# A change to a kernel

A Trainium2 kernel in raw Bass for eight cores. Each change is traced through the code before it is run; then its result is given, and at the end why.

## The inputs

From the reference program:

~~~python
kernel_name = 'mk_decoder_postln_d2_seqx_r8_5637a0'
~~~

The reference program's inputs, by name, type and shape, before any split over the cores:

~~~text
x: float32 [32, 64, 128]
ctx_1024: float32 [32, 64, 128]
mask_BxS2_bf1: bool [32, 64]
L0_attn_Wq: float32 [128, 128]
L0_attn_bq: float32 [128]
L0_attn_Wk: float32 [128, 128]
L0_attn_bk: float32 [128]
L0_attn_Wv: float32 [128, 128]
L0_attn_bv: float32 [128]
L0_xattn_Wq: float32 [128, 128]
L0_xattn_bq: float32 [128]
L0_xattn_Wk: float32 [128, 128]
L0_xattn_bk: float32 [128]
L0_xattn_Wv: float32 [128, 128]
L0_xattn_bv: float32 [128]
L0_xattn_Wo: float32 [128, 128]
L0_xattn_bo: float32 [128]
L0_ffn_Wq: float32 [128, 128]
L0_ffn_bq: float32 [128]
L0_ffn_Wk: float32 [128, 128]
L0_ffn_bk: float32 [128]
L0_ffn_Wv: float32 [128, 128]
L0_ffn_bv: float32 [128]
L0_ffn_Wo: float32 [128, 128]
L0_ffn_bo: float32 [128]
L0_ffn_Wg: float32 [128, 8]
L0_ffn_bg: float32 [8]
L0_ffn_W1: float32 [8, 128, 512]
L0_ffn_b1: float32 [8, 512]
L0_ffn_W2: float32 [8, 512, 128]
L0_ffn_b2: float32 [8, 128]
L1_attn_w_qkv: float32 [128, 384]
L1_attn_b_qkv: float32 [384]
L1_attn_w_out: float32 [128, 128]
L1_attn_b_out: float32 [128]
L1_xattn_Wq: float32 [128, 128]
L1_xattn_bq: float32 [128]
L1_xattn_Wk: float32 [128, 128]
L1_xattn_bk: float32 [128]
L1_xattn_Wv: float32 [128, 128]
L1_xattn_bv: float32 [128]
L1_xattn_Wo: float32 [128, 128]
L1_xattn_bo: float32 [128]
L1_xattn_g0: float32 [128]
L1_xattn_b0: float32 [128]
L1_xattn_g1: float32 [128]
L1_xattn_b1: float32 [128]
L1_ffn_router_w: float32 [8, 128]
L1_ffn_w_gate: float32 [8, 256, 128]
L1_ffn_w_up: float32 [8, 256, 128]
L1_ffn_w_down: float32 [8, 128, 256]
~~~

## The kernel

This version passes the check below. Parts that the changes do not touch are left out, as marked.

~~~python
from contextlib import ExitStack
import concourse.bass as bass
from concourse import mybir
F32 = mybir.dt.float32
F16 = mybir.dt.float16
BF16 = mybir.dt.bfloat16
U8 = mybir.dt.uint8
ALU = mybir.AluOpType
ACT = mybir.ActivationFunctionType
AX = mybir.AxisListType.X
P = 128
D = 128
SEQ = 64
BATCH = 32
CORES = 8
CORE_SEQS = BATCH // CORES
TOKENS = CORE_SEQS * SEQ
TILES = TOKENS // P
PAIR = P // SEQ
HEADS = 16
HD = D // HEADS
GROUPS = 4
GH = HEADS // GROUPS
HALF = HEADS // 2 * SEQ
VW = HD + 1
E = 8
D0 = 512 // P
F1 = 256 // P
INNER = (D0, F1)
BANK = 512
RING = 4
HIDDEN = 6
BIASES, BIASED = 8, 3
LAG = 4
EPS = 1e-5
MHA_SCALE = float(HD) ** -0.5
ONE_SCALE = float(D) ** -0.5
ROPE_SCALE = 0.125
MASKED = -1e8
ATT = [["0q", "0k", "0v", "row 0v"],
# ... lines 41 to 44 left out
def att_width(name):
    return E if "gate" in name else D
W_OF = {}
W_PARTS = [0]
# ... lines 49 to 54 left out
W_ATT = W_PARTS[-1]
# ... lines 56 to 60 left out
W_MIX = W_DN1 + E * F1 * D
LOAD, PART = 2048, 512
COLS = ["0q", "0k", "0q partner", "0k partner", "m0k", "m2k", "m0q", "1q", "1k", "m1q", "m1k", "m2q", "m0v", "m1v"]
C_OF = {name: n for n, name in enumerate(COLS)}
C_B1 = len(COLS)
N_COLS = C_B1 + E * D0
K_ID, K_ROPE, K_BLOCK, K_GROUP = 0, P, P + SEQ, P + SEQ + GH
K_SIGN = K_GROUP + GROUPS
K_IOTA = K_SIGN + 1
K_ROPE_Q = K_IOTA + E
N_CONST = K_ROPE_Q + SEQ
H_X, H_CONST = 0, TOKENS
H_COLS = H_CONST + N_CONST
N_HEAD = H_COLS + N_COLS
CLOCK = {"start": (5, 0), "x0T": (1, 1), "v0": (2, 2), "o0": (1, 1), "v2ctx": (3, 3), "xT": (1, 1), "q": (1, 1), "m0.o": (0, 2),
# ... lines 76 to 78 left out
    def __init__(self, sem, steps, inc=1):
        self.sem, self.steps, self.inc, self.given = sem, list(steps), inc, 0
        self.value = {x: (n + 1) * inc for n, x in enumerate(self.steps)}
        assert len(self.value) == len(self.steps)
    def after(self, step):
        return self.sem, self.value[step]
    def done(self, step):
        assert self.steps[self.given] == step, (self.steps[self.given], step)
        self.given += 1
        return self.sem, self.inc
def tensor_steps():
    first = ["x0T", "qk0", "v0", "ctxT", "s0", "kctx", "pT0", "o0", "v2ctx"]
    heads = {m: [f"m{m}.xT", f"m{m}.q", f"m{m}.s0", f"m{m}.s1", f"m{m}.pT0", f"m{m}.pT1", f"m{m}.o", f"m{m}.oT", f"m{m}.w"]
             for m in range(3)}
    heads[1].insert(2, "m1.kv")
    heads[2].insert(2, "m2.qt")
    second = ["x2T", "qk1", "v1", "s1", "pT1", "o1", "w1", "zT", "g0", "gT", "gb"]
    return first + heads[0] + second + heads[1] + heads[2] + ["x6T", "g1"]
def q_by_scalar(m, i):
    return m == 1 or i == 1
def pt1_by_scalar(m, i):
    return m == 2 or i == 0
def scalar_steps(i):
    first = ["x0T", "ctxT", "p0", "k2", "pT0"]
    heads = {m: [f"m{m}.xT"] + [f"m{m}.q"] * q_by_scalar(m, i) + [f"m{m}.p0"] + ([f"m{m}.p1", f"m{m}.pt0"] if i else [f"m{m}.pt0", f"m{m}.p1"]) + [f"m{m}.pt1"] * pt1_by_scalar(m, i)
             + [f"m{m}.oT"] for m in range(3)}
    norm = {n: [f"{n}.ln", f"{n}.rstd"] for n in ("l0", "l1", "l2", "l3")}
    second = ["x2T", "q1", "p1", "pT1", "o1", "zT", "z16", "g0", "gT"]
    return (first + norm["l0"] + heads[0] + norm["l1"] + second + norm["l2"] + heads[1] + norm["l3"] + heads[2]
            + ["gelu", "x16", "x6T"])
def vector_steps(i):
    def norm(n, pool=False, affine=False):
        return [f"{n}.stats", f"{n}.var"] + [f"{n}.ve"] * pool + [f"{n}.a"] * affine + [n]
    first = ["q0", "k0", "v0", "nm0", "k0ctx", "vctx", "rec0", "y0"]
    heads = {m: [f"m{m}.q"] * (not q_by_scalar(m, i)) + ["m1.kbd", "m1.v"] * (m == 1) + ["m2.qt"] * (m == 2)
             + [f"m{m}.mx0", f"m{m}.sc0", f"m{m}.mx1", f"m{m}.sc1"] + [f"m{m}.pt1"] * (not pt1_by_scalar(m, i))
             + [f"m{m}.den", f"m{m}.o"] + ["m2.oq"] * (m == 2) for m in range(3)}
    second = ["k1", "v1", "xb", "nm1", "rec1", "z", "z16", "gnm", "grec", "gates0", "yx", "yb"]
    return (first + norm("l0") + ["v2ctx"] + heads[0] + norm("l1") + second + norm("l2") + heads[1] + norm("l3")
            + heads[2] + norm("la", True, True) + ["m2.shift", "m2.y"] + norm("lb", True, True) + norm("l4", True)
            + ["x16"] + norm("l5", True))
def pool_steps():
    return ["k0", "k2", "la", "lb", "l4", "l5"]
def build(nc, t):
    ctx = ExitStack()
    with ctx:
        def sb(name, shape, dt=F32):
            return ctx.enter_context(nc.sbuf_tensor(name, shape, dt))
        def sem(name):
            return ctx.enter_context(nc.semaphore(name))
# ... lines 129 to 138 left out
        idle = sb("idle", [P, BANK], F16)
        kmask8 = sb("kmask8", [P, TOKENS], U8)
        kmask = sb("kmask", [P, TILES, P])
        ctx_low = sb("ctx_low", [P, TILES, P])
# ... lines 143 to 165 left out
        rden = sb("rden", [P, TILES, HEADS])
        sm = sb("sm", [P, TILES, 4])
        stats = sb("stats", [P, TILES, 6])
        mv = sb("mv", [P, TILES, 2])
        ve = sb("ve", [P, TILES, 1])
        rstd = sb("rstd", [P, TILES, 1])
        ge = sb("ge", [P, TILES, E])
        gates = sb("gates", [P, 2, TILES, E])
        gatesT = sb("gatesT", [E, TILES, P])
        gw = sb("gw", [P, 12, TILES, E])
        gm = sb("gm", [P, 8, TILES])
        x16 = sb("x16", [P, 2, 2, TOKENS], F16)
        h32 = sb("h32", [P, HIDDEN, TOKENS])
        h16 = sb("h16", [P, HIDDEN, 2, TOKENS], F16)
        banks = {x: [ctx.enter_context(nc.psum_tensor(f"bank_{x}{i}", [P, BANK], F32)) for i in range(TILES)] for x in "abcx"}
        head_in, ctx_in = sem("head_in"), sem("ctx_in")
        watt_in = [sem(f"watt_in{n}") for n in range(len(W_PARTS) - 1)]
        mask_in, b2_in, stored = sem("mask_in"), sem("b2_in"), sem("stored")
        loads = [0, 2, 1, 3] + list(range(W_GA1 // LOAD, W_MIX // LOAD))
        parts = [x for e in range(E) for x in (W_UP0 // PART + e, W_DN0 // PART + e)] + list(range(W_GA1 // PART, W_MIX // PART))
        wmix32_in = [sem(f"wmix32_in{n}") for n in loads]
        wmix_hi_in = [sem(f"wmix_hi_in{n}") for n in loads]
        filled, rotated, masked, idle_filled = sem("filled"), sem("rotated"), sem("masked"), sem("idle_filled")
        wmix_lo = Signal(sem("wmix_lo"), parts)
        pe_did = [Signal(sem(f"tensor_did{i}"), tensor_steps()) for i in range(TILES)]
        act_did = [Signal(sem(f"scalar_did{i}"), scalar_steps(i)) for i in range(TILES)]
        dve_did = [Signal(sem(f"vector_did{i}"), vector_steps(i)) for i in range(TILES)]
        pool_did = [Signal(sem(f"pool_did{i}"), pool_steps()) for i in range(TILES)]
        chunks = [(f, n) for f in range(2) for n in range(E * INNER[f])]
        experts = [(f, e) for f in range(2) for e in range(E)]
        by_vector = [(0, n) for n in range(0, E * D0, 2)] + [(1, n) for n in range(E * F1)]
        lo_by_vector = [(0, n) for n in range(3, E * D0, 4)]
        up_full = Signal(sem("up_full"), chunks)
        silu_done = Signal(sem("silu_done"), [c for c in chunks if c[0]])
        h32_by_vector = Signal(sem("hidden_by_vector"), by_vector)
        h32_by_scalar = Signal(sem("hidden_by_scalar"), [c for c in chunks if c not in by_vector])
        hi_done = Signal(sem("hidden_hi"), chunks)
        lo_by_v = Signal(sem("hidden_lo_by_vector"), lo_by_vector)
        lo_by_pool = Signal(sem("hidden_lo_by_pool"), [c for c in chunks if c not in lo_by_vector])
        h_used = Signal(sem("hidden_used"), [(f, n) for f, n in chunks if (n + 1) % INNER[f]])
        y_full = Signal(sem("y_full"), experts)
        y_read = Signal(sem("y_read"), experts)
        gate_link = Signal(sem("gate_link"), range(22))
        gate_tanh = sem("gate_tanh")
        block = ctx.enter_context(nc.Block())
        def h32_after(c):
            return (h32_by_vector if c in h32_by_vector.value else h32_by_scalar).after(c)
        def lo_after(c):
            return (lo_by_v if c in lo_by_v.value else lo_by_pool).after(c)
        def used_after(c):
            f, n = c
            return h_used.after(c) if c in h_used.value else y_full.after((f, n // INNER[f]))
        def lockstep(chain):
            live = [chain(i) for i in range(TILES)]
            while live:
                live = [c for c in live if next(c, "ended") != "ended"]
        xs = head[:, H_X:H_X + TOKENS].rearrange("p (t d) -> p t d", t=TILES)
        kc = head[:, H_CONST:H_CONST + N_CONST]
        cols = head[:, H_COLS:H_COLS + N_COLS]
        def weight(name):
            return watt[:, W_OF[name]:W_OF[name] + att_width(name)]
        def parity(ap, u):
            return ap.rearrange("p (j u i) -> p u j i", u=2, i=HD)[:, u]
        def row(name):
            return weight("row " + name)
        def col(name):
            return cols[:, C_OF[name]:C_OF[name] + 1]
        def at_bank(x, i, a=0, n=P):
            return banks[x][i][:, a:a + n]
        def scores(i, hb):
            return banks["ab"[hb]][i][:].rearrange("p (h k) -> p h k", k=SEQ)
        def attended(i):
            return at_bank("b", i, 0, HEADS * VW).rearrange("p (h w) -> p h w", h=HEADS)
        def up_bank(n):
            return banks["ab"[n % 2]][n % RING // 2]
        def y_bank(e):
            return banks["x"][e % 2][:, 0:TOKENS]
        def by_seq(ap):
            return ap.rearrange("p (s k) -> p s k", s=PAIR)
        def blocks(ap):
            return ap.unsqueeze(1).broadcast_to([P, GH, P])
# ... lines 247 to 264 left out
        def _(pe):
            mm = nc.tensor.matmul
            def transpose(out, src, n=P):
                return nc.tensor.transpose(out, src, kc[0:n, K_ID:K_ID + n])
            def prod3(out, left, right, first=True, last=True, check=False):
                mm(out, left(0), right(0), start=first, stop=False, skip_group_check=check)
                mm(out, left(0), right(1), start=False, stop=False, skip_group_check=check)
                return mm(out, left(1), right(0), start=False, stop=last, skip_group_check=check)
            def keep_clock(step, i, x="a"):
                for _ in range(CLOCK[step][i]):
                    mm(banks[x][i][:], idle[:, 0:P], idle[:], start=True, stop=True)
            def project(out, name, src):
                return mm(out, weight(name), src, start=True, stop=True)
            def with_bias(out, name):
                mm(out, first_row[:], row(name), start=True, stop=False)
            def project_tokens(out, src, name):
                return mm(out, src, weight(name), start=True, stop=True)
            def values_of(out, name, src):
                for b in range(PAIR):
                    for u in range(2):
                        last = mm(out[64 * u:64 * u + 64, b * 64:(b + 1) * 64], src[:, b * SEQ:(b + 1) * SEQ], parity(weight(name), u),
                                  start=True, stop=True)
                return last
            def single(i, a):
                pe.wait_ge(*act_did[i].after("x2T" if a else "x0T"))
                if a == 0:
                    pe.wait_ge(rotated, 1)
# ... lines 292 to 339 left out
            def mha(i, m, normed):
# ... lines 341 to 360 left out
                yield
                pe.wait_ge(*(act_did if q_by_scalar(m, i) else dve_did)[i].after(f"m{m}.q"))
                pe.wait_ge(*(dve_did[i].after("m1.kbd") if m == 1 else pool_did[i].after(f"k{m}")))
                for g in range(GROUPS):
                    for b in range(PAIR):
# ... lines 366 to 371 left out
                def transposed(hb):
                    pe.wait_ge(*act_did[i].after(f"m{m}.p{hb}"))
                    for j in range(4):
                        last = transpose(at_bank("ca"[hb], i, j * P), probs[:, i, hb, j * P:(j + 1) * P])
                    last.then_inc(*pe_did[i].done(f"m{m}.pT{hb}"))
                def attend(hb):
                    pe.wait_ge(*(dve_did if hb and not pt1_by_scalar(m, i) else act_did)[i].after(f"m{m}.pt{hb}"))
                    for j in range(4):
                        for b in range(PAIR):
                            last = mm(at_bank("b", i, (4 * hb + j) * 2 * VW, 2 * VW)[64 * b:64 * b + 64], pt[:, i, hb, j * P + b * SEQ:j * P + (b + 1) * SEQ],
                                      vpad[m][:, i, b, 4 * hb + j].rearrange("p u w -> p (u w)"), start=True, stop=True)
                    if hb == 1:
                        last.then_inc(*pe_did[i].done(f"m{m}.o"))
                        keep_clock(f"m{m}.o", i)
# ... lines 386 to 401 left out
                yield
                pe.wait_ge(*dve_did[i].after("la" if m == 2 else f"m{m}.o"))
                transpose(at_bank("c", i), zs[:, i] if m == 2 else os_[:, i].rearrange("p h d -> p (h d)")).then_inc(*pe_did[i].done(f"m{m}.oT"))
                keep_clock("oT", i)
                if m < 2:
# ... lines 407 to 437 left out
            def gate_biases(i):
                pe.wait_ge(*dve_did[i].after("gates0"))
                transpose(at_bank("c", i, 3 * P)[0:E], gates[:, 0, i]).then_inc(*pe_did[i].done("gT"))
                yield
            def add_gate_biases(i):
                pe.wait_ge(*act_did[i].after("gT"))
                pe.wait_ge(b2_in, 16)
                mm(at_bank("c", i), gatesT[:, i], b2[:], start=True, stop=True).then_inc(*pe_did[i].done("gb"))
                yield
            def before_mixture1(i):
                pe.wait_ge(watt_in[3], 16)
                yield from mha(i, 1, "l2")
                yield from mha(i, 2, "l3")
                if i == 0:
                    for step in ("m2.y", "lb"):
                        pe.wait_ge(*dve_did[i].after(step))
                        keep_clock(step, i)
                pe.wait_ge(*dve_did[i].after("l4"))
                transpose(at_bank("x", i), xs[:, i]).then_inc(*pe_did[i].done("x6T"))
                keep_clock("x6T", i)
                yield
            def gate_scores(i):
                pe.wait_ge(*act_did[i].after("x6T"))
                mm(at_bank("c", i, P, E), xT[:, i], weight("gate 1"), start=True, stop=True).then_inc(*pe_did[i].done("g1"))
                yield
            def mixture(f):
                inner, total = INNER[f], E * INNER[f]
                down = (W_DN0, W_DN1)[f]
                for i in range(TILES):
                    pe.wait_ge(*dve_did[i].after(("z16", "x16")[f]))
                if f:
                    lockstep(gate_scores)
                for n in range(total + LAG):
                    if n < total:
                        if n >= RING:
                            if f:
                                pe.wait_ge(*h32_by_vector.after((1, n - RING)))
                            else:
                                pe.wait_ge(*hi_done.after((0, n - RING)))
                                pe.wait_ge(*h32_after((0, n - RING)))
                        ups = (W_GA1, W_UP1) if f else (W_UP0,)
                        for k, first in enumerate(ups):
                            at = first + n * D
                            pe.wait_ge(*wmix_lo.after(at // PART))
                            last = prod3(up_bank(n)[:, k * TOKENS:(k + 1) * TOKENS], lambda h: wmix[:, h, at:at + D], lambda h: x16[:, f, h])
                        last.then_inc(*up_full.done((f, n)))
                    if f == 0 and n == BIASES:
                        lockstep(gate_biases)
                    if f == 0 and n == BIASES + 2:
                        lockstep(add_gate_biases)
                    if n >= LAG:
                        c = n - LAG
                        e = c // inner
                        if c % inner == 0 and e >= 2:
                            pe.wait_ge(*y_read.after((f, e - 2)))
                        at = down + c * D
                        pe.wait_ge(*wmix_lo.after(at // PART))
                        pe.wait_ge(*lo_after((f, c)))
                        for i in range(TILES):
                            last = prod3(y_bank(e)[:, i * P:(i + 1) * P], lambda h: h16[:, c % HIDDEN, h, i * P:(i + 1) * P], lambda h: wmix[:, h, at:at + D],
                                         first=c % inner == 0 and i == 0, last=c % inner == inner - 1, check=True)
                        if c % inner == inner - 1:
                            last.then_inc(*y_full.done((f, e)))
                            if f == 0 and e == E - 1:
                                for i in range(TILES):
                                    keep_clock("y", i)
                        else:
                            last.then_inc(*h_used.done((f, c)))
            lockstep(before_mixture0)
            mixture(0)
# ... lines 508 to 510 left out
        def _(act):
            go = nc.scalar.activation
            def copied(i, step, dst, src):
                act.wait_ge(*pe_did[i].after(step))
                go(dst, src, ACT.Copy).then_inc(*act_did[i].done(step))
            def norm(i, name):
                act.wait_ge(*dve_did[i].after(f"{name}.var"))
                go(ve[:, i], mv[:, i, 1:2], ACT.Ln, bias=eps[:]).then_inc(*act_did[i].done(f"{name}.ln"))
                act.wait_ge(*act_did[i].after(f"{name}.ln"))
                go(rstd[:, i], ve[:, i], ACT.Exp, scale=-0.5).then_inc(*act_did[i].done(f"{name}.rstd"))
                yield
            def softmax(i, a):
                act.wait_ge(*dve_did[i].after(f"nm{a}"))
                go(p1[:, i], at_bank("x", i, 3 * P, SEQ), ACT.Exp, bias=sm[:, i, 1:2],
                   accum_out=sm[:, i, 2:3]).then_inc(*act_did[i].done(f"p{a}"))
                yield
                if a == 0:
                    act.wait_ge(*pe_did[i].after("kctx"))
                    go(k2T[:, i], at_bank("c", i, P), ACT.Identity, bias=col("m2k")).then_inc(*act_did[i].done("k2"))
                copied(i, f"pT{a}", p1T[:, i], at_bank("a", i, 2 * P)[0:SEQ])
                yield
            def mha(i, m):
                copied(i, f"m{m}.xT", xT[:, i], at_bank("x", i))
                yield
                if q_by_scalar(m, i):
                    act.wait_ge(*pe_did[i].after(f"m{m}.q"))
                    for g in range(GROUPS):
                        at = slice(32 * g, 32 * g + 32)
                        last = go(qz[at, i, g], at_bank("x", i, P)[at], ACT.Identity, bias=col(f"m{m}q")[at])
                    last.then_inc(*act_did[i].done(f"m{m}.q"))
                yield
                def exp(hb):
                    act.wait_ge(*dve_did[i].after(f"m{m}.sc{hb}"))
                    go(probs[:, i, hb], probs[:, i, hb], ACT.Exp, scale=MHA_SCALE).then_inc(*act_did[i].done(f"m{m}.p{hb}"))
                exp(0)
                if i:
                    exp(1)
                    yield
                act.wait_ge(*pe_did[i].after(f"m{m}.pT0"))
                go(pt[:, i, 0], banks["c"][i][:], ACT.Copy).then_inc(*act_did[i].done(f"m{m}.pt0"))
                if i == 0:
                    exp(1)
                yield
                if pt1_by_scalar(m, i):
                    act.wait_ge(*pe_did[i].after(f"m{m}.pT1"))
                    go(pt[:, i, 1], banks["a"][i][:], ACT.Copy).then_inc(*act_did[i].done(f"m{m}.pt1"))
                    if m == 2 and i == TILES - 1:
                        nc.scalar.preload_act_table_set("gelu_and_others")
# ... lines 559 to 561 left out
                if m < 2:
                    act.wait_ge(*pe_did[i].after(f"m{m}.oT"))
                    go(oT[:, i], at_bank("c", i), ACT.Identity, bias=col(f"m{m}v")).then_inc(*act_did[i].done(f"m{m}.oT"))
                    yield
                else:
                    copied(i, f"m{m}.oT", oT[:, i], at_bank("c", i))
            def before_mixture0(i):
# ... lines 569 to 572 left out
                yield from softmax(i, 0)
                act.wait_ge(filled, 3)
                yield from norm(i, "l0")
                yield from mha(i, 0)
                yield from norm(i, "l1")
                copied(i, "x2T", xT[:, i], at_bank("x", i))
                yield
                act.wait_ge(*pe_did[i].after("qk1"))
                act.wait_ge(rotated, 3)
                go(qT[:, i], at_bank("x", i, P), ACT.Identity, bias=col("1q"), scale=ONE_SCALE).then_inc(*act_did[i].done("q1"))
                yield
                yield from softmax(i, 1)
                copied(i, "o1", oT[:, i], at_bank("x", i))
                yield
                copied(i, "zT", xT[:, i], at_bank("x", i))
                go(x16[:, 0, 0, i * P:(i + 1) * P], at_bank("x", i), ACT.Copy).then_inc(*act_did[i].done("z16"))
                yield
                act.wait_ge(*dve_did[i].after("gnm"))
                go(ge[:, i], at_bank("c", i, P, E), ACT.Exp, bias=sm[:, i, 1:2], accum_out=sm[:, i, 2:3]).then_inc(*act_did[i].done("g0"))
                yield
            def gate_biases(i):
                copied(i, "gT", gatesT[:, i], at_bank("c", i, 3 * P)[0:E])
                yield
            def before_mixture1(i):
                yield from norm(i, "l2")
                yield from mha(i, 1)
                yield from norm(i, "l3")
                yield from mha(i, 2)
                act.wait_ge(*pe_did[i].after("m2.w"))
                go(ys[:, i], at_bank("x", i, 2 * P), ACT.Gelu).then_inc(*act_did[i].done("gelu"))
                if i == TILES - 1:
                    nc.scalar.preload_act_table_set("silu_and_others")
                yield
                act.wait_ge(*pe_did[i].after("x6T"))
                go(x16[:, 1, 0, i * P:(i + 1) * P], at_bank("x", i), ACT.Copy).then_inc(*act_did[i].done("x16"))
                yield
                act.wait_ge(*dve_did[i].after("x16"))
                copied(i, "x6T", xT[:, i], at_bank("x", i))
                yield
            def mixture0():
                for n in range(E * D0):
                    c = (0, n)
                    bias = cols[:, C_B1 + n:C_B1 + n + 1]
                    act.wait_ge(*up_full.after(c))
                    if n >= HIDDEN:
                        act.wait_ge(*used_after((0, n - HIDDEN)))
                    go(h16[:, n % HIDDEN, 0], up_bank(n)[:, 0:TOKENS], ACT.Relu, bias=bias).then_inc(*hi_done.done(c))
                    if c in h32_by_scalar.value:
                        if n >= HIDDEN:
                            act.wait_ge(*lo_after((0, n - HIDDEN)))
                        go(h32[:, n % HIDDEN], up_bank(n)[:, 0:TOKENS], ACT.Relu, bias=bias).then_inc(*h32_by_scalar.done(c))
                    if n == BIASES:
                        lockstep(gate_biases)
            def mixture1():
                for n in range(E * F1 + 1):
                    if n < E * F1:
                        c = (1, n)
                        act.wait_ge(*up_full.after(c))
                        if n >= HIDDEN:
                            act.wait_ge(*lo_after((1, n - HIDDEN)))
                        go(h32[:, n % HIDDEN], up_bank(n)[:, 0:TOKENS], ACT.Silu).then_inc(*silu_done.done(c))
                    if n == 3:
                        act.wait_ge(*gate_link.after(12))
                        go(gw[:, 2:4], gw[:, 0:2], ACT.Tanh, scale=0.5).then_inc(gate_tanh, 1)
                    if n >= 1:
                        c = (1, n - 1)
                        act.wait_ge(*h32_by_vector.after(c))
                        if n - 1 >= HIDDEN:
                            act.wait_ge(*used_after((1, n - 1 - HIDDEN)))
                        go(h16[:, (n - 1) % HIDDEN, 0], h32[:, (n - 1) % HIDDEN], ACT.Copy).then_inc(*hi_done.done(c))
            def weights(n):
                at = slice(W_PARTS[n], W_PARTS[n + 1])
                act.dma_start(watt[:, at], t["watt"][:, at]).then_inc(watt_in[n], 16)
            weights(0)
            nc.scalar.preload_act_table_set("natural_log_exp_and_others")
            act.dma_start(kmask8[:], t["mask"]).then_inc(mask_in, 16)
            weights(2)
            weights(3)
            act.wait_ge(head_in, 16)
            lockstep(before_mixture0)
            mixture0()
# ... lines 654 to 656 left out
        def _(dve):
            v = nc.vector
            tt, stt = v.tensor_tensor, v.scalar_tensor_tensor
            def norm_stats(i, name, src):
                v.bn_stats(stats[:, i], src).then_inc(*dve_did[i].done(f"{name}.stats"))
                dve.wait_ge(*dve_did[i].after(f"{name}.stats"))
                v.bn_aggr(mv[:, i], stats[:, i]).then_inc(*dve_did[i].done(f"{name}.var"))
            def norm(i, name, src, pool=False, gain=None, shift=None, dst=None):
                dst = xs[:, i] if dst is None else dst
                norm_stats(i, name, src)
                if pool:
                    dve.wait_ge(*dve_did[i].after(f"{name}.var"))
                    v.tensor_scalar(ve[:, i], mv[:, i, 1:2], EPS, None, ALU.add).then_inc(*dve_did[i].done(f"{name}.ve"))
                if gain is not None:
                    dve.wait_ge(*dve_did[i].after(f"{name}.var"))
                    stt(zs[:, i], src, mv[:, i, 0:1], gain, ALU.subtract, ALU.mult).then_inc(*dve_did[i].done(f"{name}.a"))
                yield
                dve.wait_ge(*(pool_did[i].after(name) if pool else act_did[i].after(f"{name}.rstd")))
                if gain is None:
                    last = v.tensor_scalar(dst, src, mv[:, i, 0:1], rstd[:, i], ALU.subtract, ALU.mult)
                else:
                    dve.wait_ge(*dve_did[i].after(f"{name}.a"))
                    last = stt(dst, zs[:, i], rstd[:, i], shift, ALU.mult, ALU.add)
                last.then_inc(*dve_did[i].done(name))
                yield
            def place_values(i, m, src, step):
                for u in range(2):
                    at = slice(64 * u, 64 * u + 64)
                    last = v.tensor_copy(vpad[m][at, i, :, :, u, 0:HD], src[at].rearrange("p (b j d) -> p b j d", b=PAIR, d=HD))
                last.then_inc(*dve_did[i].done(step))
            def single(i, a):
                dve.wait_ge(*pe_did[i].after(f"qk{a}"))
                if a == 0:
                    for n, (x, dst) in enumerate((("q", qT), ("k", kT))):
                        rope = kc[:, (K_ROPE_Q, K_ROPE)[n]:(K_ROPE_Q, K_ROPE)[n] + SEQ].unsqueeze(1).broadcast_to([P, PAIR, SEQ])
                        stt(by_seq(dst[:, i]), by_seq(at_bank("xc"[n], i, (P, 0)[n])), col(f"0{x}"), rope, ALU.add, ALU.mult).then_inc(*dve_did[i].done(f"{x}0"))
                else:
                    v.tensor_scalar(kT[:, i], at_bank("c", i), col("1k"), None, ALU.add).then_inc(*dve_did[i].done("k1"))
                dve.wait_ge(*pe_did[i].after(f"v{a}"))
                tt(v1[:, i], at_bank("a", i, 0, PAIR * D)[0:SEQ].rearrange("p (b d) -> p b d", b=PAIR), row(f"{a}v")[0:SEQ].unsqueeze(1).broadcast_to([SEQ, PAIR, D]),
                   ALU.add).then_inc(*dve_did[i].done(f"v{a}"))
                if a:
                    tt(zs[:, i], xs[:, i], row("1o"), ALU.add).then_inc(*dve_did[i].done("xb"))
                yield
                dve.wait_ge(*pe_did[i].after(f"s{a}"))
# ... lines 702 to 711 left out
            def mask():
                seqs = (lambda ap: ap.rearrange("p t (s k) -> p (t s) k", s=PAIR))
                dve.wait_ge(mask_in, 16)
                v.tensor_copy(kmask[:].rearrange("p t k -> p (t k)"), kmask8[:]).then_inc(masked, 1)
                dve.wait_ge(masked, 1)
                v.reduce_max(seq_any[:], seqs(kmask[:]), AX).then_inc(masked, 1)
                dve.wait_ge(masked, 2)
                tt(seqs(ctx_low[:]), seqs(kmask[:]), seq_any[:].unsqueeze(2).broadcast_to([P, TILES * PAIR, SEQ]), ALU.subtract).then_inc(masked, 1)
                dve.wait_ge(masked, 3)
                v.tensor_scalar(amask[:], ctx_low[:], -MASKED / MHA_SCALE, None, ALU.mult).then_inc(masked, 1)
            def context(i):
                dve.wait_ge(masked, 4)
                dve.wait_ge(*pe_did[i].after("kctx"))
                stt(k0T[:, i], at_bank("b", i, P), col("m0k"), kmask[:, i], ALU.add, ALU.mult).then_inc(*dve_did[i].done("k0ctx"))
                dve.wait_ge(filled, 3)
                place_values(i, 0, at_bank("b", i, 2 * P), "vctx")
                yield
            def mha(i, m):
# ... lines 730 to 736 left out
                if m == 2:
                    dve.wait_ge(*pe_did[i].after("m2.qt"))
                    dve.wait_ge(rotated, 4)
                    tt(qt[:, i], at_bank("c", i), row("m2q"), ALU.add).then_inc(*dve_did[i].done("m2.qt"))
                yield
                for hb in range(2):
# ... lines 743 to 745 left out
                    tt(probs[:, i, hb].rearrange("p (h k) -> p h k", k=SEQ), scores(i, hb),
                       mx[:, i, hb].unsqueeze(2).broadcast_to([P, HEADS // 2, SEQ]), ALU.subtract).then_inc(*dve_did[i].done(f"m{m}.sc{hb}"))
                yield
                if not pt1_by_scalar(m, i):
# ... lines 750 to 755 left out
                dve.wait_ge(*dve_did[i].after(f"m{m}.den"))
                tt(os_[:, i], attended(i)[:, :, 0:HD], rden[:, i].unsqueeze(2).broadcast_to([P, HEADS, HD]), ALU.mult).then_inc(*dve_did[i].done(f"m{m}.o"))
                yield
            def residual(i, m, name):
                dve.wait_ge(*pe_did[i].after(f"m{m}.w"))
                yield from norm(i, name, at_bank("x", i, 2 * P))
            def before_mixture0(i):
# ... lines 763 to 777 left out
                at = slice(i * P, (i + 1) * P)
                tt(x16[:, 0, 1, at], at_bank("x", i), x16[:, 0, 0, at], ALU.subtract).then_inc(*dve_did[i].done("z16"))
                yield
                dve.wait_ge(*pe_did[i].after("g0"))
                v.reduce_max(sm[:, i, 1:2], at_bank("c", i, P, E), AX, negate=True).then_inc(*dve_did[i].done("gnm"))
                yield
            def gates0(i):
                dve.wait_ge(*act_did[i].after("g0"))
                v.reciprocal(sm[:, i, 3:4], sm[:, i, 2:3]).then_inc(*dve_did[i].done("grec"))
                dve.wait_ge(*dve_did[i].after("grec"))
                v.tensor_scalar(gates[:, 0, i], ge[:, i], sm[:, i, 3:4], None, ALU.mult).then_inc(*dve_did[i].done("gates0"))
                yield
            def residuals(i):
                tt(ys[:, i], zs[:, i], xs[:, i], ALU.add).then_inc(*dve_did[i].done("yx"))
                yield
            def add_biases(i):
                dve.wait_ge(*pe_did[i].after("gb"))
                dve.wait_ge(*y_read.after((0, BIASED - 1)))
                tt(ys[:, i], ys[:, i], at_bank("c", i), ALU.add).then_inc(*dve_did[i].done("yb"))
                yield
            def weigh(f, e):
                dve.wait_ge(*y_full.after((f, e)))
                if e == 0:
                    if f == 0:
                        for i in range(TILES):
                            dve.wait_ge(*dve_did[i].after("yx"))
                    else:
                        dve.wait_ge(*gate_link.after(21))
                else:
                    dve.wait_ge(*y_read.after((f, e - 1)))
                    if f == 0 and e == BIASED:
                        for i in range(TILES):
                            dve.wait_ge(*dve_did[i].after("yb"))
                for i in range(TILES):
                    src = xs if f and e == 0 else ys
                    dst = at_bank("c", i, 2 * P) if f == 0 and e == E - 1 else ys[:, i]
                    last = stt(dst, y_bank(e)[:, i * P:(i + 1) * P], gates[:, f, i, e:e + 1], src[:, i], ALU.mult, ALU.add)
                last.then_inc(*y_read.done((f, e)))
            def mixture0():
                inner = D0
                for n in range(E * D0 + LAG):
                    c = (0, n)
                    if n == 3:
                        lockstep(residuals)
                    if c in h32_by_vector.value:
                        bias = cols[:, C_B1 + n:C_B1 + n + 1]
                        dve.wait_ge(*hi_done.after(c))
                        if n >= HIDDEN:
                            dve.wait_ge(*lo_after((0, n - HIDDEN)))
                        v.tensor_scalar(h32[:, n % HIDDEN], up_bank(n)[:, 0:TOKENS], bias, 0.0, ALU.add, ALU.max).then_inc(*h32_by_vector.done(c))
                    if c in lo_by_v.value:
                        dve.wait_ge(*hi_done.after(c))
                        dve.wait_ge(*h32_after(c))
                        tt(h16[:, n % HIDDEN, 1], h32[:, n % HIDDEN], h16[:, n % HIDDEN, 0], ALU.subtract).then_inc(*lo_by_v.done(c))
                    if n >= LAG and (n - LAG) % inner == inner - 1:
                        weigh(0, (n - LAG) // inner)
                        if (n - LAG) // inner == BIASED - 1:
                            lockstep(add_biases)
            def gates1():
                t1, t2, one1, one2, lg, ab, k1, k2, masked, tmp = (gw[:, n] for n in (0, 1, 4, 5, 6, 7, 8, 9, 10, 11))
                tanhs, kept = gw[:, 2:4], gw[:, 8:10]
                m1, m2, c1, c2, r1, r2 = (gm[:, n] for n in (0, 1, 2, 3, 6, 7))
                iota = kc[:, K_IOTA:K_IOTA + E].unsqueeze(1).broadcast_to([P, TILES, E])
                def spread(ap):
                    return ap.unsqueeze(2).broadcast_to([P, TILES, E])
                def first_of(vals, top, c, onehot, n):
                    tt(onehot, vals, spread(top), ALU.is_equal).then_inc(*gate_link.done(n))
                    dve.wait_ge(*gate_link.after(n))
                    stt(tmp, onehot, -float(E), iota, ALU.mult, ALU.add).then_inc(*gate_link.done(n + 1))
                    dve.wait_ge(*gate_link.after(n + 1))
                    yield
                    v.tensor_reduce(c, tmp, AX, ALU.min).then_inc(*gate_link.done(n + 2))
                    dve.wait_ge(*gate_link.after(n + 2))
                    tt(onehot, tmp, spread(c), ALU.is_equal).then_inc(*gate_link.done(n + 3))
                    dve.wait_ge(*gate_link.after(n + 3))
                    yield
                for i in range(TILES):
                    dve.wait_ge(*pe_did[i].after("g1"))
                    last = v.tensor_copy(lg[:, i], at_bank("c", i, P, E))
                last.then_inc(*gate_link.done(0))
                dve.wait_ge(*gate_link.after(0))
                v.reduce_max(m1, lg, AX)
                stt(ab, lg, -1.0, lg, ALU.mult, ALU.max).then_inc(*gate_link.done(1))
                dve.wait_ge(*gate_link.after(1))
                yield
                yield from first_of(lg, m1, c1, one1, 2)
                tt(t1, lg, spread(m1), ALU.subtract)
                stt(masked, one1, -1e30, lg, ALU.mult, ALU.add).then_inc(*gate_link.done(6))
                dve.wait_ge(*gate_link.after(6))
                v.reduce_max(m2, masked, AX)
                tt(k1, ab, spread(m1), ALU.max).then_inc(*gate_link.done(7))
                dve.wait_ge(*gate_link.after(7))
                yield
                yield from first_of(masked, m2, c2, one2, 8)
                tt(t2, masked, spread(m2), ALU.subtract)
                tt(k2, ab, spread(m2), ALU.max).then_inc(*gate_link.done(12))
                dve.wait_ge(*gate_link.after(12))
                stt(k1, k1, -0.02, t1, ALU.mult, ALU.is_le)
# ... lines 876 to 883 left out
                v.reciprocal(gw[:, 10:12], gw[:, 10:12])
                tt(kept, kept, tanhs, ALU.mult).then_inc(*gate_link.done(15))
                dve.wait_ge(*gate_link.after(15))
                yield
                tt(kept, kept, gw[:, 10:12], ALU.mult).then_inc(*gate_link.done(16))
                dve.wait_ge(*gate_link.after(16))
                yield
# ... lines 891 to 895 left out
                yield
                tt(one1, one1, spread(r1), ALU.mult).then_inc(*gate_link.done(19))
                tt(one2, one2, spread(r2), ALU.mult).then_inc(*gate_link.done(20))
                dve.wait_ge(*gate_link.after(20))
                tt(gates[:, 1], one1, one2, ALU.add).then_inc(*gate_link.done(21))
                yield
            def mixture1():
                inner = F1
                gating = gates1()
                for _ in range(3):
                    next(gating)
                for n in range(E * F1 + LAG):
                    if n < E * F1:
                        c = (1, n)
                        dve.wait_ge(*silu_done.after(c))
                        tt(h32[:, n % HIDDEN], up_bank(n)[:, TOKENS:2 * TOKENS], h32[:, n % HIDDEN], ALU.mult).then_inc(*h32_by_vector.done(c))
                    for _ in range({0: 3, 1: 1, 3: 3, 4: 9}.get(n, 0)):
                        next(gating, None)
                    if n >= LAG and (n - LAG) % inner == inner - 1:
                        weigh(1, (n - LAG) // inner)
            def before_mixture1(i):
                if i == 0:
                    dve.wait_ge(watt_in[3], 16)
                    tt(row("m2q"), row("m2q"), row("m2v"), ALU.add).then_inc(rotated, 1)
                dve.wait_ge(*y_read.after((0, E - 1)))
                yield from norm(i, "l2", at_bank("c", i, 2 * P))
# ... lines 922 to 925 left out
                dve.wait_ge(*dve_did[i].after("m2.o"))
                tt(flat, flat, qt[:, i], ALU.add).then_inc(*dve_did[i].done("m2.oq"))
                dve.wait_ge(*dve_did[i].after("m2.oq"))
                yield from norm(i, "la", flat, pool=True, gain=row("g0"), shift=row("b0"), dst=zs[:, i])
                if i == 0:
                    yield
                tt(cs[:, i], xs[:, i], row("b1"), ALU.add).then_inc(*dve_did[i].done("m2.shift"))
                dve.wait_ge(*act_did[i].after("gelu"))
                tt(ys[:, i], ys[:, i], zs[:, i], ALU.add).then_inc(*dve_did[i].done("m2.y"))
                dve.wait_ge(*dve_did[i].after("m2.y"))
                yield from norm(i, "lb", ys[:, i], pool=True, gain=row("g1"), shift=cs[:, i], dst=ys[:, i])
                dve.wait_ge(*dve_did[i].after("lb"))
                yield from norm(i, "l4", ys[:, i], pool=True)
                dve.wait_ge(*act_did[i].after("x16"))
                at = slice(i * P, (i + 1) * P)
                tt(x16[:, 1, 1, at], at_bank("x", i), x16[:, 1, 0, at], ALU.subtract).then_inc(*dve_did[i].done("x16"))
                yield
            def leave(i):
                dve.wait_ge(*y_read.after((1, E - 1)))
                yield from norm(i, "l5", ys[:, i], pool=True)
            v.memset(idle[:], 0.0).then_inc(idle_filled, 1)
            dve.wait_ge(head_in, 16)
            at, partner = C_OF["0q"], C_OF["0q partner"]
            dve.wait_ge(watt_in[0], 16)
            old, new = (ap.rearrange("p (c two) -> p two c", two=2) for ap in (watt[:, 0:2 * D], rot[:]))
            tt(new[:, 0], old[:, 0], old[:, 1], ALU.subtract)
            tt(new[:, 1], old[:, 1], old[:, 0], ALU.add).then_inc(rotated, 1)
            stt(cols[:, at:at + 2], cols[:, partner:partner + 2], kc[:, K_SIGN:K_SIGN + 1], cols[:, at:at + 2], ALU.mult, ALU.add).then_inc(rotated, 1)
            v.tensor_scalar(col("1q"), col("1q"), ONE_SCALE, None, ALU.mult).then_inc(rotated, 1)
            dve.wait_ge(rotated, 3)
            lockstep(before_mixture0)
            lockstep(gates0)
            mixture0()
            lockstep(before_mixture1)
            mixture1()
            lockstep(leave)
        @block.gpsimd
        def _(pool):
            g = nc.gpsimd
            def split(n):
                at = slice(n * PART, (n + 1) * PART)
                pool.wait_ge(wmix32_in[n * PART // LOAD], 16)
                pool.wait_ge(wmix_hi_in[n * PART // LOAD], 16)
                g.tensor_tensor(wmix[:, 1, at], wmix32[:, at], wmix[:, 0, at], ALU.subtract).then_inc(*wmix_lo.done(n))
            def key_blocks(i, m):
                pool.wait_ge(*(act_did[i].after("k2") if m else dve_did[i].after("k0ctx")))
                g.tensor_tensor(kbd[m][:, i], blocks((k2T if m else k0T)[:, i]), block_mask, ALU.mult).then_inc(*pool_did[i].done(f"k{m}"))
            def power(i, name):
                pool.wait_ge(*dve_did[i].after(f"{name}.ve"))
                g.tensor_tensor(rstd[:, i], ve[:, i], half[:], ALU.pow).then_inc(*pool_did[i].done(name))
            def lo(f, n):
                c = (f, n)
                pool.wait_ge(*hi_done.after(c))
                pool.wait_ge(*h32_after(c))
                g.tensor_tensor(h16[:, n % HIDDEN, 1], h32[:, n % HIDDEN], h16[:, n % HIDDEN, 0], ALU.subtract).then_inc(*lo_by_pool.done(c))
            def load_hi(n):
                pool.dma_start(wmix[:, 0, n * LOAD:(n + 1) * LOAD], t["wmix"][:, n * LOAD:(n + 1) * LOAD]).then_inc(wmix_hi_in[n], 16)
            for m in range(3):
                g.memset(vpad[m][:].rearrange("p t b j u w -> p (t b j u w)"), 0.0)
            g.memset(qz[:].rearrange("p t g k -> p (t g k)"), 0.0)
            g.memset(eps[:], EPS)
            g.memset(half[:], -0.5)
            g.memset(first_row[:], 0.0)
            g.memset(first_row16[:], 0.0).then_inc(filled, 1)
            pool.wait_ge(filled, 1)
            for u in range(2):
                for m in range(3):
                    last = g.memset(vpad[m][64 * u:64 * u + 64, :, :, :, u, HD], 1.0)
                if u:
                    g.memset(first_row[0:1, :], 1.0)
                    last = g.memset(first_row16[0:1, :], 1.0)
                last.then_inc(filled, 1)
                pool.wait_ge(filled, u + 2)
            pool.wait_ge(head_in, 16)
            pool.wait_ge(watt_in[2], 16)
            first = W_GA1 // LOAD
            for n in loads[:first]:
                load_hi(n)
            for i in range(TILES):
                key_blocks(i, 0)
            for n in loads[first:]:
                load_hi(n)
            early = W_GA1 // PART
            for n in parts[:early]:
                split(n)
            for n in range(E * D0):
                if (0, n) in lo_by_pool.value:
                    lo(0, n)
# ... lines 1014 to 1017 left out
            for name in ("la", "lb", "l4"):
                for i in range(TILES):
                    power(i, name)
            for n in range(E * F1):
                lo(1, n)
            for i in range(TILES):
# ... lines 1024 to 1027 left out
def _arrays(inputs):
# ... lines 1029 to 1031 left out
    proj = {"0q": f["L0_attn_Wq"].T, "0k": f["L0_attn_Wk"].T, "0v": f["L0_attn_Wv"].T,
            "m1q": qkv[:, 0:D], "m1k": qkv[:, D:2 * D], "m1v": qkv[:, 2 * D:], "m1o": f["L1_attn_w_out"]}
    bias = {"0q": f["L0_attn_bq"], "0k": f["L0_attn_bk"], "0v": f["L0_attn_bv"],
            "m1q": bqkv[0:D], "m1k": bqkv[D:2 * D], "m1v": bqkv[2 * D:], "m1o": f["L1_attn_b_out"]}
    for x in "qkvo":
        proj[f"1{x}"], bias[f"1{x}"] = f[f"L0_ffn_W{x}"], f[f"L0_ffn_b{x}"]
        proj[f"m0{x}"], bias[f"m0{x}"] = f[f"L0_xattn_W{x}"].T, f[f"L0_xattn_b{x}"]
        proj[f"m2{x}"], bias[f"m2{x}"] = f[f"L1_xattn_W{x}"], f[f"L1_xattn_b{x}"]
    for x in ("g0", "b0", "g1", "b1"):
        bias[x] = f[f"L1_xattn_{x}"]
    partner = np.arange(D) ^ 1
    bias["0q partner"], bias["0k partner"] = bias["0q"][partner], bias["0k"][partner]
    bias["gate"] = f["L0_ffn_bg"]
    proj["gate 0"], proj["gate 1"] = f["L0_ffn_Wg"], f["L1_ffn_router_w"].T
    def att(name):
        return np.broadcast_to(bias[name[4:]][None], (P, att_width(name))) if name.startswith("row ") else proj[name]
    watt = np.concatenate([att(name) for part in ATT for name in part], axis=1)
    wmix = np.concatenate([
# ... lines 1050 to 1055 left out
    cols = np.concatenate([np.stack([bias[x] for x in COLS], 1), f["L0_ffn_b1"].reshape(E * D0, P).T], axis=1)
# ... lines 1057 to 1071 left out
    def by_tile(a):
        return a.reshape(TILES, P, D).transpose(1, 0, 2).reshape(P, TOKENS)
# ... lines 1074 to 1079 left out
def kernel(**inputs):
    import numpy as np
    import concourse.bacc as bacc
    from concourse.bass_utils import run_bass_kernel_spmd
    nc = bacc.Bacc("TRN2", target_bir_lowering=False, num_devices=CORES)
    cores = [{"in_" + name: np.ascontiguousarray(a) for name, a in core.items()} for core in _arrays(inputs)]
    t = {name[3:]: nc.dram_tensor(name, a.shape, mybir.dt.from_np(a.dtype), kind="ExternalInput").ap() for name, a in cores[0].items()}
    t["out"] = nc.dram_tensor("out", (TOKENS, D), F32, kind="ExternalOutput").ap()
    build(nc, t)
    r = run_bass_kernel_spmd(nc, cores, core_ids=list(range(CORES)))
    return np.concatenate([core["out"].reshape(CORE_SEQS, SEQ, D) for core in r.results], axis=0)
~~~

## The check

Each version is built for the chip and then run in the instruction-level simulator with its race detector on. The run must end, and the outputs must be finite and agree with the reference within bounds. A version can fail by a data race, a semaphore race, a deadlock, NaN or inf, wrong values, a read of memory that it has not written, or a refusal by the build. The simulator fills memory that was never written with NaN and refuses most reads of bytes that still belong to an earlier tile. The race detector takes semaphore waits and drains, with what follows from them, as order. Queue order serves between TensorE's matmuls and transposes, except in the row-tile case below; on another engine it does not order a compute instruction's write after an earlier compute instruction's read, whatever the distance. It also counts as data races, when nothing orders them, two engines on one PSUM bank and 32-partition quadrant, reads included; two matmuls from different row tiles of one tiling mode into one bank and quadrant; and two Pool instructions in which different Q7 cores both read or both write the same 16 partitions, the cores being counted from each operand's start partition. A wait on an engine's compute instruction covers its earlier compute instructions. Most reads of SBUF or PSUM bytes last written under another tensor's name are refused, padding included.

## Change 1, to the kernel above

~~~diff
--- before.py
+++ after.py
@@ -193,8 +193,8 @@
         pool_did = [Signal(sem(f"pool_did{i}"), pool_steps()) for i in range(TILES)]
         chunks = [(f, n) for f in range(2) for n in range(E * INNER[f])]
         experts = [(f, e) for f in range(2) for e in range(E)]
-        by_vector = [(0, n) for n in range(0, E * D0, 2)] + [(1, n) for n in range(E * F1)]
-        lo_by_vector = [(0, n) for n in range(3, E * D0, 4)]
+        by_vector = [(0, n) for n in range(E * D0) if n % 4 != 1] + [(1, n) for n in range(E * F1)]
+        lo_by_vector = [(0, n) for n in range(5, E * D0, 8)]
         up_full = Signal(sem("up_full"), chunks)
         silu_done = Signal(sem("silu_done"), [c for c in chunks if c[0]])
         h32_by_vector = Signal(sem("hidden_by_vector"), by_vector)
@@ -821,7 +821,7 @@
                         lockstep(residuals)
                     if c in h32_by_vector.value:
                         bias = cols[:, C_B1 + n:C_B1 + n + 1]
-                        dve.wait_ge(*hi_done.after(c))
+                        dve.wait_ge(*up_full.after(c))
                         if n >= HIDDEN:
                             dve.wait_ge(*lo_after((0, n - HIDDEN)))
                         v.tensor_scalar(h32[:, n % HIDDEN], up_bank(n)[:, 0:TOKENS], bias, 0.0, ALU.add, ALU.max).then_inc(*h32_by_vector.done(c))
~~~

### Trace

1. Hunks in diff order.
   - `by_vector` for f=0 goes from even n to all n with n % 4 != 1 (24 of 32). It sets the steps of `h32_by_vector` and, by complement, `h32_by_scalar` (n = 1, 5, ..., 29).
   - `lo_by_vector` goes from 3, 7, ..., 31 to 5, 13, 21, 29. `lo_by_pool` takes the rest.
   - In vector `mixture0`, the wait before the `tensor_scalar` that reads `up_bank(n)` goes from `hi_done.after(c)` to `up_full.after(c)`. It touches the "a" and "b" PSUM banks and `h32`.

2. Are the new step lists consistent with issue order? E*D0 = 8*4 = 32. Vector issues 0, 2, 3, 4, 6, ... in increasing n, then f=1 in increasing n, which is the order of `by_vector`, so the assertion in `done` holds. Scalar tests `if c in h32_by_scalar.value`, giving 1, 5, ..., 29 in order. Vector tests `c in lo_by_v.value` and Pool tests `(0, n) in lo_by_pool.value`. Every chunk has exactly one writer of `h32` and one of the low half.

3. Can the reassignment make a cycle? At n=5 scalar issues hi(5), then h32(5); vector waits `hi_done.after(c)` and `h32_after(c)`, here `h32_by_scalar` value 2, for lo(5). Neither needs a later vector instruction. At n=6 vector waits for lo(0) from Pool, which needs hi(0) and h32(0), both earlier. At n=11 it waits for lo(5), its own earlier work. Scalar at n=9 waits for lo(3) from Pool, which needs vector's h32(3). At n=31 vector waits for lo(25), from Pool, needing scalar's h32(25). Every wait points to a smaller n, and `weigh` runs LAG trips behind as before. No cycle appears.

4. Are the `h32` and `h16` slots safe? Slot n % 6 of `h32` is rewritten after `lo_after((0, n - HIDDEN))` on both writers, and the low-half instruction is the reader of that slot. For `h16[..., 0]` scalar waits `used_after((0, n - HIDDEN))`. The tensor engine's signal there follows its own `pe.wait_ge(*lo_after((f, c)))`, so the low-half read of the high half is also past. Both reuses stay ordered. The low-half writers still wait for `hi_done` themselves, so losing it in front of `tensor_scalar` takes no order from them.

5. Is the tensor engine's rewrite of a bank still ordered? For f=0 it waits `hi_done.after((0, n - RING))` and `h32_after((0, n - RING))`. At n=4 that is hi(0) and vector's h32(0), both readers of bank a0. At n=5 it is hi(1) and scalar's h32(1). Both reads are covered under either assignment.

6. What now orders the two reads of one bank? For c=(0, 0), `up_bank(0)` is `banks["a"][0]`. Scalar does `act.wait_ge(*up_full.after(c))`, value 1, then `go(h16[:, n % HIDDEN, 0], up_bank(n)[:, 0:TOKENS], ACT.Relu, ...)`. Vector now does `dve.wait_ge(*up_full.after(c))`, the same value 1, then `v.tensor_scalar(h32[:, n % HIDDEN], up_bank(n)[:, 0:TOKENS], ...)`. Both read columns 0 to 255 of the same bank on all 128 partitions, hence in all four quadrants.
   The old line waited for scalar's read to complete. With it gone, does another wait replace it? Vector reaches the loop after `gates0`, whose wait is `act_did ... "g0"`, issued by scalar before `mixture0()`. That says nothing of hi(0). The `n >= HIDDEN` test is false at n=0. Scalar waits for no vector h32 before hi(0). No edge runs either way.

7. Does the pair become ordered in later trips? At n=2 (bank a1) only `up_full` value 3 stands before each read. At n=3, `lockstep(residuals)` carries no wait. At n=16, vector waits for lo(10) and scalar for used(10); lo(10) needs hi(10) and h32(10), not hi(16). `up_full` for 16 follows hi(12) and h32(12). At n=30, lo(24) likewise leaves hi(30) unordered with h32(30). Only n % 4 == 1, where both reads sit on scalar, escapes.

8. Do two reads count? The Trainium skill's PSUM page says that two engines on one bank and quadrant at once collide, a ScalarE read with a VectorE read included, and that software must order them. The check states that it counts this as a data race, reads included.

9. Weighing: the step lists, slot reuse, bank reuse and waits hold; no stuck wait was found. The left-out parts of `before_mixture0` come before the loop and cannot order hi(0), issued after them on scalar, with vector's read. The dropped `hi_done` wait leaves scalar and vector reading one PSUM bank unordered, first at n=0, on every schedule as far as wait order goes. The forecast is a data race reported on bank a0.

Verdict before the run: it fails with a data race (chance of passing: 3 in 100).

### Result

The version failed with a data race.

~~~text
PsumBankConflict: PSUM bank conflict (core 0): DVE READ(bank_a0) and the earlier Activation READ(bank_a0) both use PSUM bank 0, partitions 0-31, and nothing orders them: the earlier instruction is Activation instruction #54 and engine DVE is only synchronized with Activation instructions through #53.
Prior Instruction I-1459 : ACT Activation wait:S[up_full]>=1 out=[dt.float16@h16_set:[[3072, 128], [1, 256]]] in=[dt.float32@bank_a0_set:[[512, 128], [1, 256]], dt.float32@head_set+543:[[575, 128], [1, 1]], 1, 0] func=ActivationFunctionType.Relu  update:S[hidden_hi]++1
Current Instruction I-1900 : DVE TensorScalarPtr wait:S[up_full]>=1 out=[dt.float32@h32_set:[[1536, 128], [1, 256]]] in=[dt.float32@bank_a0_set:[[512, 128], [1, 256]], dt.float32@head_set+543:[[575, 128], [1, 1]], 0] op0=AluOpType.add reverse0=False op1=AluOpType.max reverse1=False apply_transpose=False is_tensor_scalar_addr=False is_scalar_tensor_tensor=False is_tensor_tensor_scan=False negate_second_output=False  update:S[hidden_by_vector]++1
~~~

## Trying a fix

Step 6 found it. Activation #54, I-1459, is scalar's hi(0) read of bank_a0; DVE's I-1900 is vector's `tensor_scalar` read. Both wait only for up_full>=1, and DVE is synchronized through Activation #53. Restoring the `hi_done` wait orders every such pair; both new assignments stay.

~~~diff
--- before.py
+++ after.py
@@ -822,5 +822,5 @@
                     if c in h32_by_vector.value:
                         bias = cols[:, C_B1 + n:C_B1 + n + 1]
-                        dve.wait_ge(*up_full.after(c))
+                        dve.wait_ge(*hi_done.after(c))
                         if n >= HIDDEN:
                             dve.wait_ge(*lo_after((0, n - HIDDEN)))
~~~

Vector's read of each bank now follows scalar's read of the same chunk, and the next matmul there waits for both. The added risk is a cycle: vector waits for hi(n), which needs up_full(n) and, from n = 6, used(n - 6). Those need only vector work of earlier trips, the y_read of expert e - 2 included. Slot reuse keeps its waits under the new assignment, so a hidden second fault looks unlikely. Chance of passing: 94 in 100.

The patched version passed the check.

The run confirms that restoring the `hi_done` wait, with both new step lists kept, passes the check; the patched version was not run on a chip. The patch cures the fault: vector reads a bank only after scalar's high-half read of the same chunk. It gives up the change's third edit, and with it any overlap of those two reads.

## Why change 1 failed

The deciding rule is the stated check's: two engines on one PSUM bank and 32-partition quadrant need an order between them, two reads included. The Trainium skill's PSUM page agrees. Before the change, `dve.wait_ge(*hi_done.after(c))` gave that order.

A run of the failing version on the chip would likely go wrong: the same page measured ScalarE and VectorE reads of one bank × quadrant colliding, with error status 1004 and mostly wrong read data. This kernel was not run on a chip.

The trace in hindsight. The forecast of the trace was right, and by the true cause. Steps 6 and 8 decided it, and both hold.

Step 2's sentence "Every chunk has exactly one writer of `h32` and one of the low half" is too wide: for f=1 scalar's `ACT.Silu` instruction writes the `h32` slot, and vector's product then writes it again. For f=0, the part whose assignment the change moves, it holds.

In step 3 the sentence "Every wait points to a smaller n" is false. Vector's lo(5), traced in that same step, waits for hi(5) and h32(5), at the same n. Scalar issues both in its trip n=5, and neither needs lo(5) or anything after it on vector, so the absence of a cycle still follows. The patched version, which keeps both step lists and has the stronger wait, ran to its end.

Step 9 discounted the left-out part of `before_mixture0`; the message's "through #53" settles that. The later pairs of step 7, such as n=16 and n=30, were not reported by the failing run; the restored wait stands before vector's read in those trips too.

To carry over. When a wait on another engine's result is replaced by the producer's signal, list what else the old wait ordered; if both engines read one PSUM bank and quadrant, even two reads need an order.
